# Windowed attention, quantised MLP, deformable attention and expert mixture over 16 images

A Trainium2 kernel in raw Bass, and a series of changes to it. Each change is traced through the code, then its result is given.

The kernel handles 16 images in three phases: window attention per image (the `a_` signals), a phase with group-wise scales (`b_`), and attention with learned sampling offsets followed by a four-expert mixture (`c_`). In the first and last phase `run_pass` gives all five engines one order of stages, so that a turn advances several images, each in a different part. Activations stay in SBUF buffers such as `xres`, `gl` and `b_xnt`, matrix products go through the eight banks of `ps`, and `x1_dram` and `hat_dram` hold data that passes through DRAM. Each `a_` or `c_` `Signal` counts n increments per image and is primed one image ahead, so `w(name, 0)` means that the previous image is done. Dependent steps on one engine are chained by `Own`, which clears a semaphore and then counts marks on it.

## The inputs

The reference program's inputs, by name, type and shape:

~~~text
x: float32 [16, 16, 16, 96]
L0_conv_qkv_w: float32 [288, 96]
L0_conv_qkv_b: float32 [288]
L0_conv_proj_w: float32 [96, 96]
L0_conv_proj_b: float32 [96]
L0_conv_logit_scale: float32 [12, 1, 1]
L0_conv_cpb_w1: float32 [128, 2]
L0_conv_cpb_b1: float32 [128]
L0_conv_cpb_w2: float32 [12, 128]
L0_ffn_W1: float32 [384, 96]
L0_ffn_b1: float32 [384]
L0_ffn_W2: float32 [96, 384]
L0_ffn_b2: float32 [96]
L1_conv_w_q: float32 [96, 96]
L1_conv_b_q: float32 [96]
L1_conv_w_off0: float32 [3, 3, 16, 96]
L1_conv_b_off0: float32 [96]
L1_conv_ln_g: float32 [96]
L1_conv_ln_b: float32 [96]
L1_conv_w_offp: float32 [16, 2]
L1_conv_w_k: float32 [96, 96]
L1_conv_b_k: float32 [96]
L1_conv_w_v: float32 [96, 96]
L1_conv_b_v: float32 [96]
L1_conv_w_o: float32 [96, 96]
L1_conv_b_o: float32 [96]
L1_ffn_gate_w: float32 [96, 4]
L1_ffn_gate_b: float32 [4]
L1_ffn_w1: float32 [4, 96, 384]
L1_ffn_b1: float32 [4, 384]
L1_ffn_w2: float32 [4, 384, 96]
L1_ffn_b2: float32 [4, 96]
~~~

## The kernel

This version passes the check below. Parts that the changes do not touch are left out, as marked.

~~~python
from contextlib import ExitStack
import concourse.bass as bass
from concourse import mybir
F32 = mybir.dt.float32
BF16 = mybir.dt.bfloat16
I32 = mybir.dt.int32
ALU = mybir.AluOpType
ACT = mybir.ActivationFunctionType
AX = mybir.AxisListType
RMAX = bass.bass_isa.ReduceOp.max
P = 128
IMAGES = 16
SIDE = 16
TOK = SIDE * SIDE
TILES = TOK // P
C = 96
HEADS = 12
HD = C // HEADS
PAIRS = HEADS // 2
SLOT = 64
SPLIT = 6 * HD
MASKROWS = 5
MAXCOL = SPLIT + MASKROWS
FULL = MAXCOL + 3
WIN = 64
HID = 4 * C
MT = HID // P
GROUPS = 5
GIMG = IMAGES // GROUPS
QIMG = GROUPS * GIMG
EPSQ = 1e-5
QB = 128.0
LIM = QB - EPSQ
DG = 6
GC = C // DG
EXPERTS = 4
REL = 15 * 15
SHIFT = 4
ORDER_A = "apfaffapfrarpfapr"
ORDER_C = "aaokakoaaaoboeboaesbaesbokeoeabsebeobssesaoeboeessabooaes"
HBUFS = 3
YBANKS = 4
BLAG = 2
BEHIND_A = dict(p=0, r=1, a=2, f=3)
BEHIND_C = dict(o=0, s=1, k=2, b=2, a=3, e=4)
def build_program(nc, A, out):
    ctx = ExitStack()
    with ctx:
        def sb(name, shape, dt=F32):
            return ctx.enter_context(nc.sbuf_tensor(name, shape, dt))
        ident = sb("ident", [P, P])
        identb = sb("identb", [P, P], BF16)
        perm_in = sb("perm_in", [P, P])
        perm_out = sb("perm_out", [P, P])
        flip = sb("flip", [WIN, P])
        mask_q = sb("mask_q", [P, TILES, MASKROWS])
        mask_k = sb("mask_k", [P, TILES, MASKROWS])
        table = sb("table", [2, REL])
        cpb_w1 = sb("cpb_w1", [2, P])
        cpb_b1 = sb("cpb_b1", [P, 1])
        cpb_w2 = sb("cpb_w2", [P, HEADS])
        lscale = sb("lscale", [P, HEADS])
        wqkv = sb("wqkv", [P, 3 * C])
        wproj = sb("wproj", [P, C])
        w1 = sb("w1", [C, HID])
        w1s = sb("w1s", [P, HID])
        b1 = sb("b1", [P, MT])
        w2 = sb("w2", [P, MT, C])
        w2s = sb("w2s", [P, MT, C])
# ... lines 70 to 103 left out
        wmean = sb("wmean", [P, 2, GROUPS])
        y1all = sb("y1all", [P, IMAGES, MT, TOK])
        y2all = sb("y2all", [C, IMAGES, TOK])
        gm1 = sb("gm1", [P, IMAGES])
        gm2 = sb("gm2", [P, IMAGES])
        gg = sb("gg", [P, 2, GROUPS])
        ggall = sb("ggall", [P, 2, GROUPS])
        gs = sb("gs", [P, 2, GROUPS])
        qs1 = sb("qs1", [P, IMAGES])
        qs2 = sb("qs2", [P, IMAGES])
        xraw = sb("xraw", [P, TILES, C])
        xin = sb("xin", [P, TILES, C])
        xres = sb("xres", [P, TILES, C])
        norms = {h: dict(stats=sb(h + "stats", [P, TILES, 6]), mv=sb(h + "mv", [P, TILES, 2]),
                         veps=sb(h + "veps", [P, TILES]), rstd=sb(h + "rstd", [P, TILES])) for h in "ps"}
# ... lines 119 to 148 left out
        xz = sb("xz", [P, TILES, DG // 2, 2, 2 * GC])
        haty = sb("haty", [P, TILES, DG, TOK])
        hatx = sb("hatx", [P, DG, TOK])
        sc = sb("sc", [P, TILES, EXPERTS])
        gl = sb("gl", [P, TILES, EXPERTS])
        scm = sb("scm", [P, TILES])
        scs = sb("scs", [P, TILES])
        gt = sb("gt", [P, TILES, EXPERTS, EXPERTS])
        eq = sb("eq", [P, TILES, EXPERTS, EXPERTS])
        acc = sb("acc", [P, TILES, C])
        ps = ctx.enter_context(nc.psum_tensor("ps", [P, 8, 512], F32))
        def bank_bf(b):
            return ps[:, b, 0:384].bitcast(BF16).rearrange("p (a c) -> p a c", c=P)
        def tile_probs(t):
            return prob[:, 2 * t:2 * t + 2].rearrange("p a b c -> p (a b c)")[:, 0:HEADS * WIN]
        def tiles(b, n):
            return ps[:, b, 0:TILES * n].rearrange("p (t c) -> p t c", c=n)
        x1_dram = nc.dram_tensor("x1_scratch", [(IMAGES + 1) * TOK, C], F32).ap()
        hat_dram = nc.dram_tensor("hat_scratch", [2, SIDE, DG, TOK], F32).ap()
        bt_dram = nc.dram_tensor("bt_scratch", [HEADS, REL], F32).ap()
        class Signal:
            def __init__(self, name, n):
                self.sem = ctx.enter_context(nc.semaphore(name))
                self.n = n
            def at(self, i, k):
                return i * self.n + k
        made = {}
        def signals(prefix, owner, **counts):
            for k, n in counts.items():
                made[prefix + k] = (Signal(prefix + k, n), owner)
        def plain_sem(name):
            return ctx.enter_context(nc.semaphore(name))
        weights_in = plain_sem("weights_in")
        bt_dma = plain_sem("bt_dma")
        spare_out = plain_sem("spare_out")
        bias_dma = plain_sem("bias_dma")
        setup_dve = plain_sem("setup_dve")
        setup_pool = plain_sem("setup_pool")
        setup_pe = plain_sem("setup_pe")
        setup_act = plain_sem("setup_act")
        gam = [plain_sem(f"gamma{n}") for n in range(2)]
        gam_all = [plain_sem(f"gamma_all{n}") for n in range(2)]
        gam_ready = [plain_sem(f"gamma_ready{n}") for n in range(2)]
        own_sems = {k: plain_sem(k) for k in ("dve_first", "dve_mid", "dve_last", "dve_gates", "dve_sample", "pool_split")}
        signals("a_", "sp", x_in=48, x1_out=48)
        signals("a_", "dve", var=1, xn=1, qk=2, nm=2, prob=2, on=2, x1=1, var2=1, xn2=1, gm=1)
        signals("a_", "pool", rstd=1, va=1, split=1, rstd2=1)
        signals("a_", "act", xnt=1, sq=2, qkv_sb=2, v=1, copies=1, qt_sb=2, kt_sb=2, q2t_sb=2, exp=2, ot=1, ont=1,
                x2t_sb=1, y1_sb=1)
        signals("a_", "pe", xt=1, qkv=2, qt=2, kt=2, s=2, q2t=2, st=2, pv=1, otr=2, ontp=1, proj=1,
                x2t=1, y1=1)
        signals("b_", "dve", cl=QIMG, gm=QIMG)
        signals("b_", "act", h=QIMG, y2_sb=QIMG)
        signals("b_", "pe", y2=QIMG)
        signals("c_", "sp", x_in=16, hat_out=32, hat_in0=48, hat_in1=48, out=16)
        signals("c_", "dve", ycl=1, xadd=1, var=1, xn=1, cvar=1, cn=1, hat=1, mul=DG, nm=12, parts=1,
                on=2, x3=1, var3=1, xn3=1, gsub=1, acc=2)
        signals("c_", "pool", rstd=1, crstd=1, xz=1, va=1, split=1, rstd3=1)
        signals("c_", "act", xnt=1, qpad=1, q_new=1, cg=1, tnt=1, tanh=1, xst_sb=1, kv_sb=2,
                copies=1, qt_sb=2, kt_sb=2, q2t_sb=2, exp=12, ot=3, ont=1, x3t_sb=1, gexp=1, h=8)
        signals("c_", "pe", yt=1, xt=1, qc=1, q=1, conv=1, tt=1, offs=1, xst=1, kv=2,
                qt=2, kt=2, s=12, q2t=2, st=12, pv=12, otr=2, ontp=1, proj=1, x3t=1, gate=1, h1=8, y=2)
        def S(name):
            return made[name][0].sem
        def waits(eng, prefix, i):
            def w(name, k):
                sig = made[prefix + name][0]
                eng.wait_ge(sig.sem, sig.at(i, k))
            return w
        def prime(eng, who):
            for s, owner in made.values():
                if owner == who:
                    eng.sem_inc(s.sem, s.n)
        settled = {k: plain_sem("settled_" + k) for k in ("sp", "pool", "pe")}
        def settle(eng, who):
            eng.sem_inc(settled[who], 1)
        def turn_of(order, parts):
            for c in order:
                if c in parts:
                    next(parts[c])
            for rest in parts.values():
                assert next(rest, "end") == "end", "stages left over"
        def run_pass(eng, order, behind, **parts):
            last = max(behind.values())
            def turn(j, there):
                turn_of(order, {c: p(j - behind[c]) for c, p in parts.items() if there(behind[c])})
            for j in range(1, last + 1):
                turn(j, lambda n: n < j)
            with eng.Fori(last + 1, IMAGES + 1) as j:
                turn(j, lambda n: True)
            for j in range(IMAGES + 1, IMAGES + last + 1):
                turn(j, lambda n: j - n <= IMAGES)
        def kept(i, k=0):
            return slots(i)[:, TILES * C * k:TILES * C * (k + 1)].rearrange("p (t c) -> p t c", c=C)
        def queries_keys(i):
            return slots(i)[:, TILES * C:3 * TILES * C].rearrange("p (n c) -> p n c", c=HD)
        def slots(i):
            return y1all[:, bass.ds(i - 1, 1)].rearrange("p a m n -> p (a m n)")
        class Own:
            def __init__(self, eng, sem):
                self.eng, self.sem, self.n = eng, own_sems[sem], 0
                eng.sem_clear(self.sem)
            def mark(self, ins):
                ins.then_inc(self.sem, 1)
                self.n += 1
                return self.n
            def wait(self, n):
                self.eng.wait_ge(self.sem, n)
            def link(self, ins):
                self.wait(self.mark(ins))
        block = ctx.enter_context(nc.Block())
        ASETUP = 8
        DSETUP = 28
        PZERO = 15
        PSETUP = PZERO + 6
        @block.sync
        def _(sp):
# ... lines 266 to 271 left out
            for rj in range(8):
                src = bass.AP(bt_dram.tensor, bt_dram.offset + rj * 15, [[1, 8], [REL, HEADS], [1, 7 * 15 + 8]])
                sp.dma_start(ebraw[rj * 8:rj * 8 + 8, :, 0:7 * 15 + 8], src).then_inc(bt_dma, 16)
            sp.wait_ge(setup_dve, DSETUP)
            sp.wait_ge(setup_pool, PZERO)
# ... lines 277 to 281 left out
            def shifted(i):
                base = (i - 1) * TOK
                return ((bass.ds(base + SHIFT * SIDE, P), 0, slice(0, P)),
                        (bass.ds(base + SHIFT * SIDE + P, cut), 1, slice(0, cut)),
                        (bass.ds(base, P - cut), 1, slice(cut, P)))
            def project_a(i):
                w = waits(sp, "a_", i)
                w("xn", 0)
                settle(sp, "sp")
                for rows_, t, part in shifted(i):
                    sp.dma_start(xin[part, t, :], A["x"][rows_, :]).then_inc(S("a_x_in"), 16)
                for _ in range(ORDER_A.count("p")):
                    yield
            def split_a(i):
                for _ in range(3):
                    yield
            def attend_a(i):
                for _ in range(ORDER_A.count("a")):
                    yield
            def finish_a(i):
                w = waits(sp, "a_", i)
                yield
                yield
                w("x1", 1)
                settle(sp, "sp")
                for rows_, t, part in shifted(i):
                    sp.dma_start(x1_dram[rows_, :], xres[part, t, :]).then_inc(S("a_x1_out"), 16)
                for _ in range(ORDER_A.count("f") - 2):
                    yield
            run_pass(sp, ORDER_A, BEHIND_A, p=project_a, r=split_a, a=attend_a, f=finish_a)
            sp.wait_ge(S("a_x1_out"), (IMAGES + 1) * 48)
            sp.dma_start(x1_dram[IMAGES * TOK:, :].rearrange("(t p) c -> p t c", p=P), xres[:, :, :]).then_inc(spare_out, 16)
            sp.wait_ge(spare_out, 16)
            sp.wait_ge(gam_ready[1], 1)
            sp.dma_start(xraw[:, :, :], x1_dram[0:TOK, :].rearrange("(t p) c -> p t c", p=P)).then_inc(S("c_x_in"), 16)
            def offsets_c(i):
                w = waits(sp, "c_", i)
                yield
                w("xadd", 1)
                settle(sp, "sp")
                sp.dma_start(xraw[:, :, :], x1_dram[bass.ds(i * TOK, TOK), :].rearrange("(t p) c -> p t c", p=P)).then_inc(S("c_x_in"), 16)
                for _ in range(ORDER_C.count("o") - 2):
                    yield
                w("hat", 1)
                settle(sp, "sp")
                for axis in range(2):
                    sp.dma_start(hat_dram[axis].rearrange("r g q -> g r q"), hat[:, axis, :]).then_inc(S("c_hat_out"), 16)
                w("xst", 0)
                settle(sp, "sp")
                w("hat_out", 32)
                settle(sp, "sp")
                row, part = DG * TOK, DG // 2 * TOK
                for odd in range(2):
                    gs_ = slice(odd * DG // 2, (odd + 1) * DG // 2)
                    src = bass.AP(hat_dram.tensor, hat_dram.offset + SIDE * row + odd * part, [[0, SIDE // 2], [row, SIDE], [1, part]])
                    sp.dma_start(hatx[:, gs_].rearrange("p g q -> p (g q)"), src).then_inc(S("c_hat_in%d" % odd), 16)
                    for t in range(TILES):
                        src = bass.AP(hat_dram.tensor, hat_dram.offset + t * (SIDE // 2) * row + odd * part, [[row, SIDE // 2], [0, SIDE], [1, part]])
                        sp.dma_start(haty[:, t, gs_].rearrange("p g q -> p (g q)"), src).then_inc(S("c_hat_in%d" % odd), 16)
                yield
            def sample_c(i):
                for _ in range(ORDER_C.count("s")):
                    yield
            def split_c(i):
                for _ in range(ORDER_C.count("k")):
                    yield
            def scores_c(i):
                for _ in range(ORDER_C.count("b")):
                    yield
            def attend_c(i):
                for _ in range(ORDER_C.count("a")):
                    yield
            def experts_c(i):
                w = waits(sp, "c_", i)
                base = (i - 1) * TOK
                for _ in range(ORDER_C.count("e") - 1):
                    yield
                w("acc", 2)
                settle(sp, "sp")
                sp.dma_start(out[bass.ds(base, TOK), :].rearrange("(t p) c -> p t c", p=P), acc[:, :, :]).then_inc(S("c_out"), 16)
                yield
            run_pass(sp, ORDER_C, BEHIND_C, o=offsets_c, s=sample_c, k=split_c, b=scores_c, a=attend_c, e=experts_c)
            sp.wait_ge(S("c_out"), (IMAGES + 1) * 16)
        @block.gpsimd
        def _(pool):
            g = nc.gpsimd
            prime(pool, "pool")
            def setup(ins):
                ins.then_inc(setup_pool, 1)
# ... lines 371 to 391 left out
            def power(half, ready):
                n = norms[half]
                g.tensor_tensor(n["rstd"][:], n["veps"][:], neghalf[:, 0:TILES], ALU.pow).then_inc(S(ready), 1)
            def values_in(w, values, ready):
                w("pv", 0)
                w("v", 1)
                settle(pool, "pool")
                g.tensor_copy(va[:, :, :, 0:HD], values).then_inc(ready, 1)
            def split(own, src, ready):
                st = stack[:].rearrange("p a t h c -> p (a t h) c")
                rs = res[:].rearrange("p a t h c -> p (a t h) c")
                half = (slice(0, TILES * HEADS), slice(TILES * HEADS, 2 * TILES * HEADS))
                own.link(g.tensor_copy(st[:, :, 0:HD], src))
                own.link(g.tensor_tensor(rs, src, st[:, :, 0:HD], ALU.subtract))
                own.link(g.tensor_copy(st[:, :, HD:2 * HD], rs))
                yield
# ... lines 408 to 421 left out
            def split_a(i):
                w = waits(pool, "a_", i)
                own = Own(pool, "pool_split")
                w("qk", 2)
                w("q2t", 0)
# ... lines 427 to 429 left out
            def attend_a(i):
                values_in(waits(pool, "a_", i), v_new[:], S("a_va"))
                for _ in range(5):
                    yield
# ... lines 434 to 448 left out
            def offsets_c(i):
                w = waits(pool, "c_", i)
                yield
                w("var", 1)
                power("p", "c_rstd")
                yield
                yield
                yield
                yield
                yield
                w("cvar", 1)
                power("p", "c_crstd")
                for _ in range(5):
                    yield
                w("xst", 0)
                w("xn", 1)
                settle(pool, "pool")
                for odd in range(2):
                    ins = g.tensor_copy(xz[:, :, :, odd, GC * odd:GC * odd + GC],
                                        f_xn[:].rearrange("p t (b a k) -> p t b a k", a=2, k=GC)[:, :, :, odd, :])
                ins.then_inc(S("c_xz"), 1)
                yield
            def sample_c(i):
                for _ in range(ORDER_C.count("s")):
                    yield
            def split_c(i):
                w = waits(pool, "c_", i)
                own = Own(pool, "pool_split")
                w("kv_sb", 2)
                w("q_new", 1)
# ... lines 479 to 482 left out
            def scores_c(i):
                for _ in range(ORDER_C.count("b")):
                    yield
            def attend_c(i):
                w = waits(pool, "c_", i)
                w("pv", 0)
                w("kv_sb", 2)
# ... lines 490 to 494 left out
                power("s", "c_rstd3")
                for _ in range(ORDER_C.count("a") - 9):
                    yield
            def experts_c(i):
                for _ in range(ORDER_C.count("e")):
                    yield
            run_pass(pool, ORDER_C, BEHIND_C, o=offsets_c, s=sample_c, k=split_c, b=scores_c, a=attend_c, e=experts_c)
        @block.vector
        def _(dve):
# ... lines 504 to 509 left out
            def setup(ins):
                ins.then_inc(setup_dve, 1)
                n[0] += 1
                dve.wait_ge(setup_dve, n[0])
# ... lines 514 to 551 left out
            def normed(half, dst, srcs):
                n = norms[half]
                for t in range(TILES):
                    ins = v.tensor_scalar(dst[:, t, :], srcs[t], n["mv"][:, t, 0:1], n["rstd"][:, t:t + 1], ALU.subtract, ALU.mult)
                return ins
            def both(v_):
                return [v_[:, t, :] for t in range(TILES)]
# ... lines 559 to 570 left out
            def project_a(i):
                w = waits(dve, "a_", i)
                own = Own(dve, "dve_first")
                w("x_in", 48)
                v.tensor_copy(kept(i), xin[:])
                norm("p", own, both(xin), 1e-6, "a_var")
# ... lines 577 to 594 left out
            def split_a(i):
                w = waits(dve, "a_", i)
                own = Own(dve, "dve_sample")
                w("qkv_sb", 2)
                for t in range(TILES):
# ... lines 600 to 607 left out
            def attend_a(i):
                w = waits(dve, "a_", i)
                own = Own(dve, "dve_mid")
                yield
                for t in range(TILES):
# ... lines 613 to 624 left out
            def finish_a(i):
                w = waits(dve, "a_", i)
                own = Own(dve, "dve_last")
                for t in range(TILES):
                    w("otr", t + 1)
# ... lines 630 to 633 left out
                w("proj", 1)
                v.tensor_tensor(xres[:], kept(i), tiles(7, C), ALU.add).then_inc(S("a_x1"), 1)
                w("x1", 1)
                norm("s", own, both(xres), 1e-5, "a_var2")
                yield
                w("rstd2", 1)
                normed("s", b_xn, both(xres)).then_inc(S("a_xn2"), 1)
                yield
                w("y1_sb", 1)
# ... lines 643 to 646 left out
            def gammas(n, gm, qs):
                v.tensor_reduce(gg[:, n], gm[:, 0:QIMG].rearrange("p (g n) -> p g n", n=GIMG), AX.X, ALU.max).then_inc(gam[n], 1)
                own = Own(dve, "dve_first")
                dve.wait_ge(gam_all[n], 1)
                own.link(v.tensor_scalar(gs[:, n], ggall[:, n], EPSQ, None, ALU.add))
# ... lines 652 to 656 left out
                dve.wait_ge(gam_ready[n], 1)
            dve.wait_ge(S("a_gm"), IMAGES + 1)
            gammas(0, gm1, qs1)
            own = Own(dve, "dve_first")
            w = waits(dve, "b_", 1)
            for n in range(QIMG + BLAG):
# ... lines 663 to 674 left out
            def offsets_c(i):
                w = waits(dve, "c_", i)
                own = Own(dve, "dve_first")
                own.link(v.tensor_scalar(ycl[:], y2all[:, bass.ds(i - 1, 1), :].rearrange("p a n -> p (a n)"),
                                         qs2[0:C, bass.ds(i - 1, 1)], LIM, ALU.mult, ALU.min))
                v.tensor_scalar(ycl[:], ycl[:], -LIM, None, ALU.max).then_inc(S("c_ycl"), 1)
                yield
                w("x_in", 16)
                w("yt", 1)
                v.tensor_tensor(xin[:], xraw[:], tiles(0, C), ALU.add).then_inc(S("c_xadd"), 1)
                w("xadd", 1)
                v.tensor_copy(kept(i), xin[:])
                norm("p", own, both(xin), 1e-6, "c_var")
                yield
                w("rstd", 1)
                w("xz", 0)
                normed("p", f_xn, both(xin)).then_inc(S("c_xn"), 1)
                yield
                yield
                yield
                yield
                w("conv", 1)
                norm("p", own, both(tiles(0, C)), 1e-3, "c_cvar")
                yield
                w("crstd", 1)
                own.link(normed("p", tn, both(tiles(0, C))))
                row = lambda x: x[:, :].rearrange("p (a c) -> p a c", a=1).to_broadcast([P, TILES, C])
                own.link(v.tensor_tensor(tn[:], tn[:], row(lng), ALU.mult))
                v.tensor_tensor(tn[:], tn[:], row(lnb), ALU.add).then_inc(S("c_cn"), 1)
                yield
                yield
                yield
                w("hat_out", 0)
                w("tanh", 1)
                flat = lambda x: x[:].rearrange("p a n -> p (a n)")
                own.link(v.scalar_tensor_tensor(flat(th), flat(th), SIDE / 2.0, flat(posc), ALU.mult, ALU.add))
                own.link(v.scalar_tensor_tensor(flat(hat), flat(th), -1.0, flat(th), ALU.mult, ALU.min))
                v.tensor_scalar(flat(hat), flat(hat), 1.0, 0.0, ALU.add, ALU.max).then_inc(S("c_hat"), 1)
                yield
                yield
            def sample_c(i):
                w = waits(dve, "c_", i)
                for g in range(DG):
                    if g % 3 == 0:
                        w("hat_in%d" % (g // 3), 48)
                    x = hatx[:, g:g + 1, :].to_broadcast([P, TILES, TOK])
                    v.tensor_tensor(haty[:, :, g, :], haty[:, :, g, :], x, ALU.mult).then_inc(S("c_mul"), 1)
                    yield
                for _ in range(ORDER_C.count("s") - DG):
                    yield
            def split_c(i):
                for _ in range(ORDER_C.count("k")):
                    yield
            def scores_c(i):
                w = waits(dve, "c_", i)
                own = Own(dve, "dve_mid")
                yield
                yield
                for u in range(12):
                    t, pq, a = u // 6, u // 2 % 3, u % 2
                    w("s", u + 1)
                    v.tensor_reduce(nm[:, t, a, 2 * pq:2 * pq + 2], ps[:, 2 + a, :].rearrange("p (b n) -> p b n", n=TOK),
                                    AX.X, ALU.max, negate=True).then_inc(S("c_nm"), 1)
                    if a:
                        yield
                w("nm", 12)
                negmax_parts(own, slice(0, TILES)).then_inc(S("c_parts"), 1)
                yield
            def attend_c(i):
                w = waits(dve, "c_", i)
                own = Own(dve, "dve_last")
                for _ in range(7):
                    yield
                w("ontp", 0)
                for t in range(TILES):
                    w("otr", t + 1)
                    divide(own, t, 4 + t).then_inc(S("c_on"), 1)
                yield
                yield
                w("proj", 1)
                w("acc", -1)
                v.tensor_tensor(xres[:], kept(i), tiles(5, C), ALU.add).then_inc(S("c_x3"), 1)
                w("x3", 1)
                norm("s", own, both(xres), 1e-5, "c_var3")
                yield
                w("rstd3", 1)
                normed("s", b_xn, both(xres)).then_inc(S("c_xn3"), 1)
                yield
                w("gate", 1)
                own.link(v.tensor_copy(gl[:], tiles(5, EXPERTS)))
                own.link(v.tensor_reduce(scm[:], gl[:], AX.X, ALU.max))
                v.tensor_tensor(gl[:], gl[:], scm[:].to_broadcast([P, TILES, EXPERTS]), ALU.subtract).then_inc(S("c_gsub"), 1)
                yield
            def experts_c(i):
                w = waits(dve, "c_", i)
                own = Own(dve, "dve_gates")
                w("gexp", 1)
                own.link(v.tensor_reduce(scs[:], gl[:], AX.X, ALU.add))
                own.link(v.reciprocal(scs[:], scs[:]))
                own.link(v.tensor_tensor(sc[:], gl[:], scs[:].to_broadcast([P, TILES, EXPERTS]), ALU.mult))
                yield
                for t in range(TILES):
                    other = sc[:, t:t + 1, :].to_broadcast([P, EXPERTS, EXPERTS])
                    mine = sc[:, t, :].to_broadcast([P, EXPERTS, EXPERTS])
                    own.mark(v.tensor_tensor(gt[:, t], other, mine, ALU.is_gt))
                    own.mark(v.tensor_tensor(eq[:, t], other, mine, ALU.is_equal))
                own.wait(own.n)
                for t in range(TILES):
                    own.mark(v.tensor_tensor(eq[:, t], eq[:, t], tri[:], ALU.mult))
                own.wait(own.n)
                own.link(v.tensor_tensor(gt[:], gt[:], eq[:], ALU.add))
                yield
                own.link(v.tensor_reduce(eq[:, :, :, 0], gt[:], AX.X, ALU.add))
                own.link(v.tensor_scalar(eq[:, :, :, 0], eq[:, :, :, 0], 1.5, None, ALU.is_lt))
                own.link(v.tensor_tensor(sc[:], sc[:], eq[:, :, :, 0], ALU.mult))
                yield
                own.link(v.tensor_reduce(scs[:], sc[:], AX.X, ALU.add))
                own.link(v.tensor_scalar(scs[:], scs[:], 1e-9, None, ALU.add))
                own.link(v.reciprocal(scs[:], scs[:]))
                own.link(v.tensor_tensor(sc[:], sc[:], scs[:].to_broadcast([P, TILES, EXPERTS]), ALU.mult))
                for _ in range(4):
                    yield
                for half in range(2):
                    if half == 0:
                        w("out", 0)
                    w("y", half + 1)
                    for e in range(2):
                        src = acc if half or e else xres
                        for t in range(TILES):
                            ins = v.scalar_tensor_tensor(acc[:, t, :], tiles(7, 2 * C)[:, t, C * e:C * e + C],
                                                         sc[:, t, 2 * half + e:2 * half + e + 1], src[:, t, :], ALU.mult, ALU.add)
                            if e == 0:
                                own.mark(ins)
                        if e == 0:
                            own.wait(own.n)
                    ins.then_inc(S("c_acc"), 1)
                    if half == 0:
                        w("acc", 1)
                        for _ in range(ORDER_C.count("e") - 8):
                            yield
                yield
            run_pass(dve, ORDER_C, BEHIND_C, o=offsets_c, s=sample_c, k=split_c, b=scores_c, a=attend_c, e=experts_c)
        @block.scalar
        def _(act):
# ... lines 819 to 821 left out
            def setup(ins):
                ins.then_inc(setup_act, 1)
                n[0] += 1
                act.wait_ge(setup_act, n[0])
# ... lines 826 to 837 left out
            act.wait_ge(setup_pool, PSETUP)
            def copies(src, ready):
                for x, b in ((0, 3), (1, 2)):
                    d = stack[:, x].rearrange("p t h c -> p (t h) c")
                    one = src[:, TILES * HEADS * x:TILES * HEADS * (x + 1)]
                    a.copy(d[:, :, HD * b:HD * b + HD], one)
                    ins = a.copy(d[:, :, HD * (b + 2):HD * (b + 2) + HD], one)
                ins.then_inc(ready, 1)
            def turned(w, sig, k, x, t, bank):
                w(sig, k)
                return a.copy(stackt[:, x, :, P * t:P * t + P], bank_bf(bank))
# ... lines 849 to 924 left out
            def offsets_c(i):
                w = waits(act, "c_", i)
                yield
                yield
                w("xt", 1)
                a.copy(f_xnt[0:C, :], ps[0:C, 0, 0:TOK]).then_inc(S("c_xnt"), 1)
                yield
                w("qc", 1)
                w("q", 1)
                qc = ps[0:C, 0, 0:TOK].rearrange("p (r c) -> p r c", c=SIDE)
                a.copy(qpad[0:C, 0, 1:1 + SIDE, 1:SIDE], qc[:, :, 0:SIDE - 1])
                a.copy(qpad[0:C, 1, 1:1 + SIDE, :], qc)
                a.copy(qpad[0:C, 2, 1:1 + SIDE, 0:SIDE - 1], qc[:, :, 1:SIDE]).then_inc(S("c_qpad"), 1)
                a.copy(kept(i, 1), ps[:, 0, TOK:TOK + TILES * C].rearrange("p (t c) -> p t c", c=C)).then_inc(S("c_q_new"), 1)
                yield
                yield
                yield
                yield
                w("cn", 1)
                a.activation(tn[:], tn[:], ACT.Gelu).then_inc(S("c_cg"), 1)
                yield
                w("tt", 1)
                a.copy(tnt[0:C, :], ps[0:C, 0, 0:TOK]).then_inc(S("c_tnt"), 1)
                yield
                w("offs", 1)
                a.activation(th[:].rearrange("p a n -> p (a n)"), ps[0:C, 0, :], ACT.Tanh).then_inc(S("c_tanh"), 1)
                yield
                yield
                yield
            def sample_c(i):
                w = waits(act, "c_", i)
                for _ in range(7):
                    yield
                w("xst", 1)
                a.copy(xst[0:C, :], ps[0:C, 1, 0:TOK]).then_inc(S("c_xst_sb"), 1)
                for t in range(TILES):
                    w("kv", t + 1)
                    a.copy(slots(i)[:, 2 * TILES * C:].rearrange("p (a t c) -> p t a c", a=2, c=C)[:, t],
                           ps[:, 1, 0:2 * C].rearrange("p (a c) -> p a c", a=2)).then_inc(S("c_kv_sb"), 1)
                    yield
            def split_c(i):
                w = waits(act, "c_", i)
                w("q2t", 0)
                w("q_new", 1)
                w("kv_sb", 2)
                copies(queries_keys(i), S("c_copies"))
                for _ in range(ORDER_C.count("k")):
                    yield
            def scores_c(i):
                w = waits(act, "c_", i)
                w("st", 0)
                for t in range(TILES):
# ... lines 977 to 984 left out
            def attend_c(i):
                w = waits(act, "c_", i)
                def values_out(s):
                    w("pv", 4 * (s + 1))
                    a.copy(ot[:, s, :], ps[:, 1, TOK:2 * TOK]).then_inc(S("c_ot"), 1)
# ... lines 990 to 1013 left out
            def experts_c(i):
                w = waits(act, "c_", i)
                for e in range(EXPERTS):
                    for k in range(2):
                        n_ = (2, 1)[k] * TOK
                        w("h1", 2 * e + k + 1)
                        a.activation(hb[:, e % 2].rearrange("p m n -> p (m n)")[:, 2 * TOK * k:2 * TOK * k + n_], ps[:, 6, 0:n_],
                                     ACT.Gelu).then_inc(S("c_h"), 1)
                        yield
                        if e and k == 0:
                            yield
                yield
            run_pass(act, ORDER_C, BEHIND_C, o=offsets_c, s=sample_c, k=split_c, b=scores_c, a=attend_c, e=experts_c)
        @block.tensor
        def _(pe):
            m = nc.tensor
            prime(pe, "pe")
            def mm(o, l, r, start=True, stop=True):
                return m.matmul(o, l, r, start=start, stop=stop)
            def turn(bank, x, t):
                for b in range(PAIRS):
                    ins = m.transpose(bank_bf(bank)[:, b, :], stack[:, x, t].rearrange("p h c -> p (h c)")[:, P * b:P * b + P], identb[:])
                return ins
            def cols(t):
                return slice(P * t, P * t + P)
# ... lines 1039 to 1055 left out
            def window(t, k):
                return slice(P * t + WIN * k, P * t + WIN * k + WIN)
# ... lines 1058 to 1071 left out
            def split_a(i):
                for _ in range(3):
                    yield
# ... lines 1075 to 1161 left out
            def offsets_c(i):
                w = waits(pe, "c_", i)
                w("tanh", 0)
                w("ycl", 1)
                for t in range(TILES):
                    ins = m.transpose(tiles(0, C)[:, t, :], ycl[:, cols(t)], ident[0:C, 0:C])
                ins.then_inc(S("c_yt"), 1)
                yield
                yield
                w("xn", 1)
                for t in range(TILES):
                    ins = m.transpose(ps[0:C, 0, cols(t)], f_xn[:, t, :], ident[:])
                ins.then_inc(S("c_xt"), 1)
                yield
                w("xnt", 1)
                mm(ps[0:C, 0, 0:TOK], wq[:], f_xnt[:]).then_inc(S("c_qc"), 1)
                for t in range(TILES):
                    ins = mm(ps[:, 0, TOK + C * t:TOK + C * t + C], f_xnt[:, cols(t)], wq[:])
                ins.then_inc(S("c_q"), 1)
                yield
                w("qpad", 1)
                w("q_new", 1)
                for t in range(TILES):
                    o = tiles(0, C)[:, t, :]
                    for k in range(9):
                        r0 = 8 * t + k // 3
                        mm(o, qpad[:, k % 3, r0:r0 + 8, :].rearrange("p r c -> p (r c)"), wconv[:, k, :], k == 0, False)
                    ins = mm(o, onesb[:], cbias3[:], False, True)
                    if t == 0:
                        yield
                ins.then_inc(S("c_conv"), 1)
                yield
                yield
                yield
                w("cg", 1)
                for t in range(TILES):
                    ins = m.transpose(ps[0:C, 0, cols(t)], tn[:, t, :], ident[:])
                ins.then_inc(S("c_tt"), 1)
                yield
                w("tnt", 1)
                for k in range(2):
                    ins = mm(ps[0:C, 0, TOK * k:TOK * k + TOK], woffp[:, k, :], tnt[:])
                ins.then_inc(S("c_offs"), 1)
                yield
                yield
                yield
            def sample_c(i):
                w = waits(pe, "c_", i)
                for _ in range(3):
                    yield
                w("kv_sb", 0)
                w("xz", 1)
                for odd in range(2):
                    w("mul", 3 * (odd + 1))
                    settle(pe, "pe")
                    for t in range(TILES):
                        for b in range(DG // 2):
                            ins = mm(ps[32 * b:32 * b + 32, 1, 0:TOK], xz[:, t, b, odd, :], haty[:, t, DG // 2 * odd + b, :],
                                     t == 0 and odd == 0, t == TILES - 1 and odd == 1)
                    if odd == 0:
                        for _ in range(3):
                            yield
                ins.then_inc(S("c_xst"), 1)
                yield
                w("xst_sb", 1)
                for t in range(TILES):
                    if t:
                        w("kv_sb", t)
                    mm(ps[:, 1, 0:2 * C], xst[:, cols(t)], wkv[:]).then_inc(S("c_kv"), 1)
                    yield
            def split_c(i):
                for _ in range(ORDER_C.count("k")):
                    yield
            def scores_c(i):
                w = waits(pe, "c_", i)
                w("split", 1)
                w("copies", 1)
# ... lines 1239 to 1265 left out
            def attend_c(i):
                w = waits(pe, "c_", i)
                def values(n):
                    pq, k = n // 2, n % 2
# ... lines 1270 to 1324 left out
            def experts_c(i):
                w = waits(pe, "c_", i)
                def up(e, k):
                    if e == 0 and k == 0:
                        w("x3t_sb", 1)
                    w("h", 2 * e + k)
                    for m_ in (0, 1) if k == 0 else (2,):
                        ins = mm(ps[:, 6, TOK * (m_ % 2):TOK * (m_ % 2) + TOK], we1[:, e, cols(m_)], b_xnt[:])
                    ins.then_inc(S("c_h1"), 1)
                def down(e):
                    if e % 2 == 0:
                        w("acc", e // 2)
                        mm(ps[:, 7, 0:TILES * 2 * C], onesb[:], bias3[:, e // 2].rearrange("p t n -> p (t n)"), True, False)
                    w("h", 2 * e + 2)
                    for t in range(TILES):
                        for k in range(MT):
                            ins = mm(tiles(7, 2 * C)[:, t, C * (e % 2):C * (e % 2) + C], hb[:, e % 2, k, cols(t)], we2[:, e, k, :],
                                     False, t == TILES - 1 and k == MT - 1 and e % 2 == 1)
                    if e % 2:
                        ins.then_inc(S("c_y"), 1)
                up(0, 0)
                yield
                up(0, 1)
                yield
                for e in range(1, EXPERTS):
                    up(e, 0)
                    yield
                    down(e - 1)
                    yield
                    up(e, 1)
                    yield
                down(EXPERTS - 1)
                yield
            run_pass(pe, ORDER_C, BEHIND_C, o=offsets_c, s=sample_c, k=split_c, b=scores_c, a=attend_c, e=experts_c)
def _constants():
    import numpy as np
# ... lines 1361 to 1392 left out
    c["posc"] = np.ascontiguousarray(np.tile(np.stack([y, x], 1), (DG, 1, 1)).astype(np.float32))
    c["tri"] = np.ascontiguousarray(np.broadcast_to(np.tril(np.ones((EXPERTS, EXPERTS), np.float32), -1), (P, EXPERTS, EXPERTS)))
    return c
def _layout(a):
    import numpy as np
    row = lambda v: np.asarray(v).reshape(1, -1)
    T = lambda v: np.ascontiguousarray(np.asarray(v).T)
    def full(*v):
        v = np.concatenate(v, 0)
        return np.concatenate([v, np.zeros((P - v.shape[0],) + v.shape[1:], v.dtype)], 0)
    L = {"x": np.ascontiguousarray(a["x"]).reshape(IMAGES * TOK, C)}
# ... lines 1404 to 1439 left out
def kernel(**inputs):
# ... lines 1441 to 1447 left out
    for name, a in given.items():
        a = _np.ascontiguousarray(a)
        arrays[f"in_{name}"] = a
        aps[name] = nc.dram_tensor(f"in_{name}", a.shape, _mybir.dt.from_np(a.dtype), kind="ExternalInput").ap()
    out = nc.dram_tensor("out_0", (IMAGES * TOK, C), _mybir.dt.float32, kind="ExternalOutput").ap()
    build_program(nc, aps, out)
    r = _run(nc, [arrays], core_ids=[0])
    return _np.asarray(r.results[0]["out_0"]).reshape(IMAGES, SIDE, SIDE, C)
~~~

## The check

Each version is built for the chip and then run in the instruction-level simulator with its race detector on. The run must end, and the outputs must be finite and agree with the reference within bounds. A version can fail by a data race (a PSUM bank conflict among them), a semaphore race, a deadlock, NaN or inf, wrong values, a read of memory that it has not written, or a refusal by the build. The simulator fills memory that was never written with NaN and refuses most reads of bytes that still belong to an earlier tile.

## Change 1, to the kernel above

~~~diff
--- before.py
+++ after.py
@@ -37,7 +37,7 @@
 REL = 15 * 15
 SHIFT = 4
 ORDER_A = "apfaffapfrarpfapr"
-ORDER_C = "aaokakoaaaoboeboaesbaesbokeoeabsebeobssesaoeboeessabooaes"
+ORDER_C = "eeeeeeeeeeeeaaaaaaaaaaaakkkbbbbbbbbbsssssssssoooooooooooo"
 HBUFS = 3
 YBANKS = 4
 BLAG = 2
@@ -189,7 +189,7 @@
         gam = [plain_sem(f"gamma{n}") for n in range(2)]
         gam_all = [plain_sem(f"gamma_all{n}") for n in range(2)]
         gam_ready = [plain_sem(f"gamma_ready{n}") for n in range(2)]
-        own_sems = {k: plain_sem(k) for k in ("dve_first", "dve_mid", "dve_last", "dve_gates", "dve_sample", "pool_split")}
+        own_sems = {k: plain_sem(k) for k in ("dve_first", "dve_mid", "dve_last", "dve_sample", "pool_split")}
         signals("a_", "sp", x_in=48, x1_out=48)
         signals("a_", "dve", var=1, xn=1, qk=2, nm=2, prob=2, on=2, x1=1, var2=1, xn2=1, gm=1)
         signals("a_", "pool", rstd=1, va=1, split=1, rstd2=1)
@@ -767,7 +767,7 @@
                 yield
             def experts_c(i):
                 w = waits(dve, "c_", i)
-                own = Own(dve, "dve_gates")
+                own = Own(dve, "dve_first")
                 w("gexp", 1)
                 own.link(v.tensor_reduce(scs[:], gl[:], AX.X, ALU.add))
                 own.link(v.reciprocal(scs[:], scs[:]))
~~~

The change rewrites `ORDER_C` so that each part's stages run consecutively, in the order e, a, k, b, s, o, and makes `experts_c` on the vector engine use `dve_first` instead of `dve_gates`. Two things are to be checked: whether the `experts_c` and `offsets_c` chains never have `dve_first` in use at once, and whether no engine's wait under the new order depends on work queued behind it.

`Own` clears its semaphore when `experts_c` or `offsets_c` takes its first step, and on the vector engine both now name `dve_first`. In a turn all 12 `e` steps run before the first `o` step, and the next turn's `e` follows the last `o`. `experts_c` makes 21 marks (3 + 4 + 2 + 1 + 3 + 4, and 2 in each half), and its last `own.wait(own.n)` asks for all 21. In `offsets_c` the last link, on `flat(hat)`, asks for the running total `n`. At each clear every increment has landed and no wait is left.

`run_pass` gives every engine one sequence: in turn j, parts `e`, `a`, `k`, `b`, `s`, `o` of images j-4, j-3, j-2, j-2, j-1, j. Waits on an earlier part of the same image name an earlier turn, or `k` ahead of `b`. For image i-1, `w("acc", -1)` in `attend_c` needs `e`, ahead of `a`; `w("xst", 0)` in `offsets_c` needs `s`, ahead of `o`; `w("tanh", 0)` needs the previous turn. These waits point backwards, and the stages inside a part keep their old order, so no circle forms. The reuse of `gl` and `xres` by the next image stays behind the links in `experts_c` and `w("acc", -1)`.

Verdict: it passes the check.

Result: the version passed the check.

## Change 2, on top of change 1

~~~diff
--- before.py
+++ after.py
@@ -180,7 +180,6 @@
             return ctx.enter_context(nc.semaphore(name))
         weights_in = plain_sem("weights_in")
         bt_dma = plain_sem("bt_dma")
-        spare_out = plain_sem("spare_out")
         bias_dma = plain_sem("bias_dma")
         setup_dve = plain_sem("setup_dve")
         setup_pool = plain_sem("setup_pool")
@@ -310,8 +309,6 @@
                     yield
             run_pass(sp, ORDER_A, BEHIND_A, p=project_a, r=split_a, a=attend_a, f=finish_a)
             sp.wait_ge(S("a_x1_out"), (IMAGES + 1) * 48)
-            sp.dma_start(x1_dram[IMAGES * TOK:, :].rearrange("(t p) c -> p t c", p=P), xres[:, :, :]).then_inc(spare_out, 16)
-            sp.wait_ge(spare_out, 16)
             sp.wait_ge(gam_ready[1], 1)
             sp.dma_start(xraw[:, :, :], x1_dram[0:TOK, :].rearrange("(t p) c -> p t c", p=P)).then_inc(S("c_x_in"), 16)
             def offsets_c(i):
~~~

The change removes the semaphore `spare_out`, the DMA that stores `xres` into the last `TOK` rows of `x1_dram`, and the wait for it. Two things are to be checked: whether every `x1_dram` store has landed before the first load into `xraw` reads its rows, and whether all rows that the load in `offsets_c` reads for the last image have been written.

`finish_a` issues three stores into `x1_dram` per image, 48 increments of `a_x1_out`, and the signal counts from one primed image. `sp.wait_ge(S("a_x1_out"), (IMAGES + 1) * 48)` asks for 816 = 48 + 16 * 48, so each store has given its full 16. The DMA page of the Trainium skill takes that full count as the proof that data has landed. SP issues the first `xraw` load behind this wait, so rows 0 to 255 are in place.

`x1_dram` has (IMAGES + 1) * TOK = 4352 rows. `shifted` takes 128 + cut + (128 - cut) = 256 rows for image i, in the block that starts at `base = (i - 1) * TOK`; the last block starts at 3840 and stops below row 4096. The load in `offsets_c` takes `x1_dram[bass.ds(i * TOK, TOK), :]`, and that part runs up to i = 16. Its last load reads rows 4096 to 4351, which no remaining store writes, so the simulator supplies NaN there.

A chip would lose no output: `offsets_c` adds `xraw` for images 1 to 16 only, and this block would serve a seventeenth.

Verdict: it produces NaN or inf.

Result: the version produced NaN or inf.

~~~text
NonfiniteError: x1_scratch has 24576 nan elements, 100%
~~~

## Change 3, on top of change 1

~~~diff
--- before.py
+++ after.py
@@ -180,7 +180,6 @@
             return ctx.enter_context(nc.semaphore(name))
         weights_in = plain_sem("weights_in")
         bt_dma = plain_sem("bt_dma")
-        spare_out = plain_sem("spare_out")
         bias_dma = plain_sem("bias_dma")
         setup_dve = plain_sem("setup_dve")
         setup_pool = plain_sem("setup_pool")
@@ -200,7 +199,7 @@
         signals("b_", "dve", cl=QIMG, gm=QIMG)
         signals("b_", "act", h=QIMG, y2_sb=QIMG)
         signals("b_", "pe", y2=QIMG)
-        signals("c_", "sp", x_in=16, hat_out=32, hat_in0=48, hat_in1=48, out=16)
+        signals("c_", "sp", x_in=16, hat_out=32, hat_in=96, out=16)
         signals("c_", "dve", ycl=1, xadd=1, var=1, xn=1, cvar=1, cn=1, hat=1, mul=DG, nm=12, parts=1,
                 on=2, x3=1, var3=1, xn3=1, gsub=1, acc=2)
         signals("c_", "pool", rstd=1, crstd=1, xz=1, va=1, split=1, rstd3=1)
@@ -310,8 +309,6 @@
                     yield
             run_pass(sp, ORDER_A, BEHIND_A, p=project_a, r=split_a, a=attend_a, f=finish_a)
             sp.wait_ge(S("a_x1_out"), (IMAGES + 1) * 48)
-            sp.dma_start(x1_dram[IMAGES * TOK:, :].rearrange("(t p) c -> p t c", p=P), xres[:, :, :]).then_inc(spare_out, 16)
-            sp.wait_ge(spare_out, 16)
             sp.wait_ge(gam_ready[1], 1)
             sp.dma_start(xraw[:, :, :], x1_dram[0:TOK, :].rearrange("(t p) c -> p t c", p=P)).then_inc(S("c_x_in"), 16)
             def offsets_c(i):
@@ -334,10 +331,10 @@
                 for odd in range(2):
                     gs_ = slice(odd * DG // 2, (odd + 1) * DG // 2)
                     src = bass.AP(hat_dram.tensor, hat_dram.offset + SIDE * row + odd * part, [[0, SIDE // 2], [row, SIDE], [1, part]])
-                    sp.dma_start(hatx[:, gs_].rearrange("p g q -> p (g q)"), src).then_inc(S("c_hat_in%d" % odd), 16)
+                    sp.dma_start(hatx[:, gs_].rearrange("p g q -> p (g q)"), src).then_inc(S("c_hat_in"), 16)
                     for t in range(TILES):
                         src = bass.AP(hat_dram.tensor, hat_dram.offset + t * (SIDE // 2) * row + odd * part, [[row, SIDE // 2], [0, SIDE], [1, part]])
-                        sp.dma_start(haty[:, t, gs_].rearrange("p g q -> p (g q)"), src).then_inc(S("c_hat_in%d" % odd), 16)
+                        sp.dma_start(haty[:, t, gs_].rearrange("p g q -> p (g q)"), src).then_inc(S("c_hat_in"), 16)
                 yield
             def sample_c(i):
                 for _ in range(ORDER_C.count("s")):
@@ -716,7 +713,7 @@
                 w = waits(dve, "c_", i)
                 for g in range(DG):
                     if g % 3 == 0:
-                        w("hat_in%d" % (g // 3), 48)
+                        w("hat_in", 48 * (g // 3 + 1))
                     x = hatx[:, g:g + 1, :].to_broadcast([P, TILES, TOK])
                     v.tensor_tensor(haty[:, :, g, :], haty[:, :, g, :], x, ALU.mult).then_inc(S("c_mul"), 1)
                     yield
~~~

The change replaces `hat_in0` and `hat_in1` by one semaphore, `hat_in`, counting to 96 per image, and removes `spare_out` with its store into `x1_dram`. Two things are to be checked: whether `hat_in` reaching the 48 threshold means that the first three loads into `hatx` and `haty` have landed, and whether the `x1_dram` rows loaded in `offsets_c` for the last image have been written.

In `offsets_c` SP issues six loads in a row with no wait among them: for `odd` 0 one into `hatx` and two into `haty`, then the same for `odd` 1. Each adds 16 to `c_hat_in`. At g = 0 `sample_c` on the vector engine waits for 48 above the image's starting count and then multiplies `haty[:, :, g, :]` by `hatx`. The DMA page of the Trainium skill states that a DMA's 16 increments need not arrive together, that only all 16 prove landing, and that DMAs in flight on one semaphore fill each other's count. Eight increments from each of the six loads make 6 * 8 = 48, with none of the first three complete. The wait can pass while `hatx` and `haty` lack data.

The stores in `finish_a` use blocks at `base = (i - 1) * TOK`, the last starting at row 3840, while the load for i = 16 reads rows 4096 to 4351. With the spare store gone these rows are unwritten, a second fault. It needs turn 16; image 1's wait on `hat_in` stands in turn 2, so the semaphore race is met first.

Verdict: it fails with a semaphore race.

Result: the version failed with a semaphore race.

~~~text
SemaphoreRace: DVE (I-1389) waits for semaphore $167 c_hat_in >= 144, which can be met by SP (I-213) (incremented it to 112), SP (I-214) (incremented it to 128), SP (I-215) (incremented it to 144) and also by SP (I-216) (incremented it to 160), SP (I-217) (incremented it to 176), SP (I-218) (incremented it to 192): on hardware the wait may pass after either.
~~~

## Change 4, to the kernel above

~~~diff
--- before.py
+++ after.py
@@ -37,7 +37,7 @@
 REL = 15 * 15
 SHIFT = 4
 ORDER_A = "apfaffapfrarpfapr"
-ORDER_C = "aaokakoaaaoboeboaesbaesbokeoeabsebeobssesaoeboeessabooaes"
+ORDER_C = "eeeeeeeeeeeeaaaaaaaaaaaakkkbbbbbbbbbsssssssssoooooooooooo"
 HBUFS = 3
 YBANKS = 4
 BLAG = 2
~~~

The change rewrites `ORDER_C` so that within a turn each part's stages run consecutively, in the order e, a, k, b, s, o, on every engine. Two things are to be checked: whether every semaphore wait is met by work that no engine has queued behind that wait, and whether buffers shared across images, such as `gl`, `xres` and `b_xnt`, are overwritten only after their last read.

`turn_of` steps the same string on all five engines, so turn j holds part `e` of image j-4, `a` of j-3, `k` and `b` of j-2, `s` of j-1 and `o` of j, in that sequence. `sample_c` waits for `hat_in0` and `xz` from `o` one turn earlier, `scores_c` for `split` from `k` just ahead, and `experts_c` for `gexp` from `a` one turn earlier. `w("xst", 0)` in `offsets_c` needs `s` of image i-1, ahead in the same turn. Inside `e`, `down(2)` waits for `acc` 1, which needs the `y` of `down(1)` and, through `w("out", 0)`, the store of the image before. Each of these waits looks backwards.

`attend_c` of image i shares its turn with `experts_c` of image i-1, which precedes it. The two reads of `gl` there are linked, so they finish before `tensor_copy(gl[:], ...)`. `xres` is rewritten behind `w("acc", -1)`, count 2i-1, which the previous image's first half posts after its `xres` reads are waited for. The scalar engine waits for all eight `h1` of image i-1, posted by the matmuls that read `b_xnt`, before it enters `a`. For each of the three, the last read precedes the overwrite.

Verdict: it passes the check.

Result: the version passed the check.
